# A change to a kernel

A Trainium2 kernel in raw Bass. Each change is traced through the code before it is run; then its result is given, and at the end why.

## The inputs

The reference program's inputs, by name, type and shape:

~~~text
x: float32 [8, 2048, 256]
adj: int32 [2048, 2048]
L0_gnn_Wq: float32 [256, 256]
L0_gnn_bq: float32 [256]
L0_gnn_Wk: float32 [256, 256]
L0_gnn_bk: float32 [256]
L0_gnn_Wv: float32 [256, 256]
L0_gnn_bv: float32 [256]
L0_gnn_Wo: float32 [256, 256]
L0_gnn_bo: float32 [256]
L0_gnn_gamma: float32 [256]
L0_gnn_beta: float32 [256]
L1_gnn_W: float32 [256, 256]
L1_gnn_a: float32 [128]
~~~

## The kernel

This version passes the check below. Parts that the changes do not touch are left out, as marked.

~~~python
import math
from contextlib import ExitStack
import concourse.bass as bass
from concourse import mybir
ALU = mybir.AluOpType
ACT = mybir.ActivationFunctionType
AXIS_FREE = mybir.AxisListType.X
F32 = mybir.dt.float32
F16 = mybir.dt.float16
BF16 = mybir.dt.bfloat16
I32 = mybir.dt.int32
I8 = mybir.dt.int8
F8 = mybir.dt.float8e4
REDUCE_MAX = bass.bass_isa.ReduceOp.max
P = 128
F = 256
FC = F // P
# ... lines 18 to 23 stand in the diff
QG = 512
QT = QG // P
CLIP = 10.0
SCALE = float(DH) ** -0.5
# ... lines 28 to 34 left out
MINUS_DST = 2
RATIO = 3
DMA = 16
def allocators(nc, ctx, phase):
    def sb(name, shape, dt):
        return ctx.enter_context(nc.sbuf_tensor(f"{phase}_{name}", shape, dt))
    def ps(name, shape, dt):
        return ctx.enter_context(nc.psum_tensor(f"{phase}_{name}", shape, dt))
    def sem(name):
        return ctx.enter_context(nc.semaphore(f"{phase}_{name}"))
    return sb, ps, sem
def hold(engine, semaphore, value, held):
    engine.wait_ge(semaphore, value)
    engine.sem_inc(held, 1)
class Scratch:
    def __init__(self, nc, B, N):
        NT = N // P
        self.q = nc.dram_tensor("q_split", [B, PAIRS, 2, P, N], F16, kind="Internal")
        self.k = nc.dram_tensor("k_split", [B, PAIRS, 2, P, N], F16, kind="Internal")
        self.v = nc.dram_tensor("v_split", [B, H, P, NT * 2 * DV], F16, kind="Internal")
# ... lines 55 to 61 stand in the diff
class Constants:
    def __init__(self, nc, ctx, N):
        sb, ps, sem = allocators(nc, ctx, "const")
# ... lines 65 to 71 stand in the diff
        self.minus_half = sb("minus_half", [P, 16], F32)
        self.eps = sb("eps", [P, 16], F32)
        self.exp_bias = sb("exp_bias", [P, 1], F32)
        self.source_bias = sb("source_bias", [P, 1], F32)
        self.edge_bytes = sb("edge_bytes", [P, N // P, N], I8)
    def for_layer0(self, nc, ctx, N):
        sb, ps, sem = allocators(nc, ctx, "layer0")
# ... lines 79 to 85 left out
    def for_layer1(self, nc, ctx, N):
        sb, ps, sem = allocators(nc, ctx, "layer1")
        self.no_edge = sb("no_edge", [P, N], I8)
def prepare_weights(nc, c, w):
    with ExitStack() as ctx:
        sb, ps, sem = allocators(nc, ctx, "weights")
        raw = sb("raw_weights", [P, 4, FC, F], F32)
        a_rows = sb("a_rows", [P, 2, DH], F32)
        product = sb("product", [P, 2, FC * H, DH], F32)
        turned = [ps(f"turned{i}", [P, FC, F], F32) for i in range(4)]
        raw_loaded = sem("raw_loaded")
        w1_loaded = sem("w1_loaded")
# ... lines 98 to 102 left out
        product_ready = sem("product_ready")
        sp_held = sem("sp_held")
        block = ctx.enter_context(nc.Block())
        @block.sync
# ... lines 107 to 113 stand in the diff
            with nc.allow_non_contiguous_dma(reason="two small bias columns"):
                for dst, name in ((c.bq, "bq"), (c.bk, "bk")):
                    sp.dma_start(dst[:], w[name].rearrange("(c p) -> p c", p=P)).then_inc(rows_loaded, DMA)
            hold(sp, rows_loaded, 6 * DMA, sp_held)
        @block.gpsimd
        def _(pool):
            nc.gpsimd.memset(c.minus_half[:], -0.5)
# ... lines 121 to 124 left out
            nc.gpsimd.memset(c.ident[:], 0.0).then_inc(cleared, 1)
# ... lines 126 to 131 left out
        def _(pe):
            pe.wait_ge(raw_loaded, 4 * DMA)
            pe.wait_ge(ident_ready, 1)
            for m in range(4):
                for oc in range(FC):
                    for fc in range(FC):
                        mm = nc.tensor.transpose(turned[m][:, fc, oc * P:(oc + 1) * P],
                                                 raw[:, m, oc, fc * P:(fc + 1) * P], c.ident[:])
                mm.then_inc(turned_ready, 1)
        @block.scalar
        def _(act):
            for m, dst in enumerate((c.wqT, c.wkT, c.wvT, c.woT)):
                act.wait_ge(turned_ready, m + 1)
                nc.scalar.copy(dst[:], turned[m][:]).then_inc(copied, 1)
# ... lines 146 to 163 stand in the diff
def project_layer0(nc, c, s, x, adj, B, N):
    NT = N // P
    STEP = 512
    TT = STEP // P
    ITERATIONS = B * N // (2 * STEP)
    ROWS = NT // ITERATIONS
    assert ROWS * ITERATIONS == NT
    HALF = 8
    HALVES = NT // HALF
    x_steps = x.rearrange("b n f -> (b n) f").rearrange("(i t p) f -> i p t f", p=P, t=TT)
    adj_rows = adj.rearrange("(i p) j -> i p j", p=P)
    STEPS = N // STEP
    assert STEPS % 2 == 0
    with ExitStack() as ctx:
        sb, ps, sem = allocators(nc, ctx, "project")
        x_in = [sb(f"x_in{i}", [P, TT, F], F32) for i in range(2)]
# ... lines 180 to 190 left out
        x_loaded = [sem(f"x_loaded{i}") for i in range(2)]
# ... lines 192 to 201 left out
        ones_ready = sem("ones_ready")
# ... lines 203 to 208 left out
        sp_held = sem("sp_held")
# ... lines 210 to 222 left out
            def batch(b, last):
                for st in range(STEPS):
                    i = st % 2
                    if not (last and st + 2 >= STEPS):
                        load_x(b, st + 2)
                    for q, (r, half) in turns.items():
                        row = ROWS * (STEPS // 2 * b + st // 2) + r
                        if q // 2 == i and half == 0 and not (isinstance(row, int) and row == NT - 1):
                            hold(sp, adj_coded, row + 2, sp_held)
                            load_adj(row + 1)
                    for m in range(2 * PAIRS):
                        hold(sp, low_ready, 2 + 2 * PAIRS * (STEPS * b + st) + m + 1, sp_held)
                        dst = (s.q, s.k)[m // PAIRS][bass.ds(b, 1), m % PAIRS, :, :, st * STEP:(st + 1) * STEP]
                        sp.dma_start(dst.rearrange("o s p w -> p (o s) w"), split[i][m][:]
                                     ).then_inc(split_stored[i], DMA)
                    hold(sp, v_split, STEPS * b + st + 1, sp_held)
                    wide = TT * 2 * DV
                    dst = s.v[bass.ds(b, 1), :, :, st * wide:(st + 1) * wide]
                    sp.dma_start(dst.rearrange("o h p w -> p (o h) w"),
                                 v_out[i][:].rearrange("p (h t) s d -> p h (t s d)", h=H)).then_inc(v_stored[i], DMA)
                    wide = TT * DV
                    dst = s.v32[bass.ds(b, 1), :, :, st * wide:(st + 1) * wide]
                    sp.dma_start(dst.rearrange("o h p w -> p (o h) w"),
                                 v_sum[i][:].rearrange("p (h t) d -> p h (t d)", h=H)).then_inc(v_stored[i], DMA)
# ... lines 247 to 388 left out
def attend_layer0(nc, c, s, B, N):
    NQ, NCH = N // QG, N // CHUNK
# ... lines 391 to 393 left out
    UNITS = BODY_UNITS * PAIR_COUNT
    GROUPS = 2 * NQ
    NT = N // P
    S_RING, P_RING, O_RING = 2, 8, 4
# ... lines 398 to 401 left out
    with ExitStack() as ctx:
        sb, ps, sem = allocators(nc, ctx, "attend0")
# ... lines 404 to 406 left out
        values = [sb(f"values{i}", [P, NT, 2, DV], F16) for i in range(2)]
# ... lines 408 to 412 left out
        scaled = sb("scaled", [P, NCH * QT, DH], F32)
        context = [sb(f"context{i}", [P, QT, DH], F32) for i in range(2)]
        s_ps = [ps(f"s_ps{i}", [P, KT, QG], F32) for i in range(S_RING)]
        o_ps = [ps(f"o_ps{i}", [P, QT, P], F32) for i in range(O_RING)]
# ... lines 417 to 431 left out
        sp_held = sem("sp_held")
# ... lines 433 to 470 left out
            def batch(b, last):
                for h in range(H):
                    for g in range(NQ):
                        if g == 0 and not (last and h == H - 1):
                            load_head(b, h + 1)
                        store_group(b, h, g)
# ... lines 477 to 606 left out
        def _(pool):
# ... lines 608 to 650 left out
            pool.sem_inc(group_free, 2)
            iteration(0, last=False)
            with pool.Fori(1, PAIR_COUNT - 1) as it:
                iteration(it, last=False)
            iteration(PAIR_COUNT - 1, last=True)
def finish_layer0(nc, c, s, x, B, N):
# ... lines 657 to 951 stand in the diff
    BLOCKS = COLS // P
    MM = 512
    with ExitStack() as ctx:
        sb, ps, sem = allocators(nc, ctx, "prepare1")
        edge = sb("edge_all", [P, B, NT, 2 * H], F32)
# ... lines 957 to 963 left out
        rows = sb("src_rows_sb", [P, BLOCKS, P], F32)
        ones = sb("ones16", [P, P], BF16)
        rows_ps = ps("rows_ps", [P, BLOCKS, P], F32)
        degree = ps("degree", [P, N], F32)
        loaded = sem("edge_loaded")
# ... lines 969 to 971 left out
        dve_step = sem("dve_step")
# ... lines 973 to 975 left out
        ones_ready = sem("ones_ready")
# ... lines 977 to 980 left out
        stored = sem("stored")
        sp_held = sem("sp_held")
# ... lines 983 to 1027 left out
        def _(dve):
# ... lines 1029 to 1049 left out
            nc.vector.tensor_scalar(c.no_edge[:], degree[:], 0.0, ONE_IN_F8, ALU.is_equal, ALU.mult).then_inc(no_edge_ready, 1)
            dve.wait_ge(no_edge_ready, 1)
def attend_layer1(nc, c, s, out, B, N):
    NT = N // P
    TH = NT // 2
    PAIR = 2
    UNITS = NT // PAIR
    BODY_UNITS = H * UNITS
    S_RING, G_RING = 4, 4
# ... lines 1059 to 1063 left out
    LEVELS = NT.bit_length() - 1
    PREP_STEPS = 5 + LEVELS
    assert BODY_UNITS % S_RING == 0 and BODY_UNITS % G_RING == 0 and H * BANKS % PSUM_BANKS == 0 and B > 2
    with ExitStack() as ctx:
# ... lines 1068 to 1074 stand in the diff
        total = sb("total", [P, TH, DV], F32)
        total_high = [sb(f"total_high{i}", [P, DV], BF16) for i in range(2)]
        total_low = [sb(f"total_low{i}", [P, DV], F16) for i in range(2)]
        sign = [sb(f"sign{i}", [P, PAIR, N], I8) for i in range(S_RING)]
        positive = [sb(f"positive{i}", [P, PAIR, N], I8) for i in range(G_RING)]
        negative = [sb(f"negative{i}", [P, PAIR, N], I8) for i in range(G_RING)]
        sums = [sb(f"sums{i}", [P, NT, DV], F32) for i in range(2)]
        inverse = sb("inverse", [P, NT], F32)
        hidden = sb("hidden", [P, NT, F], F32)
        x1 = [sb(f"x1_{k}", [P, TH, F], F32) for k in range(2)]
        work = [sb(f"work{k}", [P, TH, F], F32) for k in range(2)]
        stats = [sb(f"stats{k}", [P, TH, 6], F32) for k in range(2)]
        moments = [sb(f"moments{k}", [P, TH, 2], F32) for k in range(2)]
        var_eps = [sb(f"var_eps{k}", [P, TH], F32) for k in range(2)]
        rstd = [sb(f"rstd{k}", [P, TH], F32) for k in range(2)]
        shift = [sb(f"shift{k}", [P, TH], F32) for k in range(2)]
        acc = [ps(f"acc{k}", [P, BANK_T, 2, DV], F32) for k in range(PSUM_BANKS)]
        src_loaded = [sem(f"src_loaded{i}") for i in range(2)]
        head_loaded = [sem(f"head_loaded{i}") for i in range(2)]
        x1_loaded = [sem(f"x1_loaded{k}") for k in range(2)]
        prep_step = sem("prep_step")
# ... lines 1096 to 1107 left out
        mid_ready = sem("mid_ready")
        stats_ready = sem("stats_ready")
        moments_ready = sem("moments_ready")
        variance_ready = sem("variance_ready")
        held = sem("held")
        rstd_ready = sem("rstd_ready")
        shift_ready = sem("shift_ready")
        normed = sem("normed")
        stored = [sem(f"out_stored{k}") for k in range(2)]
        sp_held = sem("sp_held")
# ... lines 1118 to 1124 left out
        def _(sp):
            def load_head(b, h):
                head = H * b + h
                bb, hh = (b, h) if h < H else (b + 1, h - H)
                i = hh % 2
                counted = isinstance(head, int)
# ... lines 1131 to 1137 stand in the diff
                sp.dma_start(factors[hh][:].rearrange("p k t -> p (k t)"), at).then_inc(head_loaded[i], DMA)
                if not (counted and head < 2):
                    hold(sp, sign_ready, NT * (head - 1), sp_held)
                at = s.src[bass.ds(head * NT, NT), :].rearrange("t p -> (t p)").partition_broadcast(P)
                sp.dma_start(src_row[i][:], at).then_inc(src_loaded[i], DMA)
            def half_of(t, b, k):
                return t[bass.ds(b, 1), k * TH * P:(k + 1) * TH * P, :].rearrange("o (t p) f -> p (o t) f", p=P)
            def load_x1(b, k):
                if not (isinstance(b, int) and b == 0):
                    hold(sp, normed, 2 * b + k + 1, sp_held)
                sp.dma_start(x1[k][:], half_of(s.x1, b, k)).then_inc(x1_loaded[k], DMA)
            def store_out(b, k):
                hold(sp, normed, 2 + 2 * b + k + 1, sp_held)
                sp.dma_start(half_of(out, b, k), work[k][:]).then_inc(stored[k], DMA)
            def batch(b, first=False, last=False):
                for h in range(H):
                    if not (last and h == H - 1):
                        load_head(b, h + 1)
                    if h == H - 1 and not first:
                        for k in range(2):
                            store_out(b - 1, k)
                            load_x1(b, k)
# ... lines 1160 to 1174 left out
            def take_rstd(b, k):
                pool.wait_ge(moments_ready, 2 + 2 * b + k + 1)
                nc.gpsimd.tensor_tensor(var_eps[k][:], moments[k][:, :, 1], c.eps[:, 0:TH], ALU.add
                                        ).then_inc(variance_ready, 1)
                pool.wait_ge(variance_ready, 2 * b + k + 1)
                nc.gpsimd.tensor_tensor(rstd[k][:], var_eps[k][:], c.minus_half[:, 0:TH], ALU.pow
                                        ).then_inc(rstd_ready, 1)
# ... lines 1182 to 1245 left out
            def batch(b, first=False):
                for u in range(BODY_UNITS):
                    h, q = u // UNITS, u % UNITS
                    for j2 in range(PAIR):
                        take_sign(b, u, j2)
                        if h == H - 1 and not first:
                            t = PAIR * q + j2
                            norm(b - 1, t // TH, t % TH)
                    if u in EXP_AFTER and not first:
                        exponential(b - 1, EXP_AFTER.index(u))
# ... lines 1256 to 1264 left out
        def _(dve):
# ... lines 1266 to 1279 left out
            def multiply(b, h, side):
                head = H * b + h
                i = h % 2
                if side == 0:
                    dve.wait_ge(head_loaded[i], 2 * DMA * loads_of(b, h))
                    if not (isinstance(head, int) and head < 2):
                        dve.wait_ge(matrices_free, G_RING + UNITS * (head - 1))
# ... lines 1287 to 1293 stand in the diff
            def take_low(b, h):
                dve.wait_ge(prep_step, PREP_STEPS * (H * b + h) + 3)
                nc.vector.tensor_tensor(low[h % 2][:], product[:], high[h % 2][:], ALU.subtract
                                        ).then_inc(prep_step, 1)
            def add_values(b, h, level):
# ... lines 1299 to 1301 left out
                else:
                    dve.wait_ge(prep_step, PREP_STEPS * (H * b + h) + 4 + level)
                    pairs = total[:, 0:width, :], total[:, width:2 * width, :]
                nc.vector.tensor_tensor(total[:, 0:width, :], *pairs, ALU.add).then_inc(prep_step, 1)
            def split_total(b, h, part):
                head = H * b + h
                i = h % 2
                dve.wait_ge(prep_step, PREP_STEPS * head + 4 + LEVELS + part)
                if part == 0:
                    nc.vector.tensor_copy(total_high[i][:], total[:, 0, :]).then_inc(prep_step, 1)
# ... lines 1312 to 1363 left out
            def take_moments(b, k):
                hold(dve, stats_ready, 2 * b + k + 1, held)
                hold(dve, shift_ready, 2 * b + k + 1, held)
                for t in range(TH):
                    last = nc.vector.bn_aggr(moments[k][:, t, :], stats[k][:, t, :])
                last.then_inc(moments_ready, 1)
# ... lines 1370 to 1427 left out
            def batch(b, first=False, last=False):
                for u in range(BODY_UNITS):
                    take_positive(b, u)
                    if u > 0:
                        take_negative(b, u - 1)
                        extras(b, u - 1, first, last)
                take_negative(b, BODY_UNITS - 1)
                extras(b, BODY_UNITS - 1, first, last)
# ... lines 1436 to 1453 left out
def program(nc, x, adj, weights, out):
    B, N, _ = x.shape
# ... lines 1456 to 1484 left out
~~~

## The check

Each version is built for the chip and then run in the instruction-level simulator with its race detector on. The run must end, and the outputs must be finite and agree with the reference within bounds. A version can fail by a data race, a semaphore race, a deadlock, NaN or inf, wrong values, a read of memory that it has not written, or a refusal by the build. The simulator fills memory that was never written with NaN and refuses most reads of bytes that still belong to an earlier tile.

## Change 1, to the kernel above

~~~diff
--- before.py
+++ after.py
@@ -18,6 +18,7 @@
 H = 4
 DH = F // H
 DV = DH + 1
+VW = DH + 2
 PAIRS = H // 2
 CHUNK = 256
 KT = CHUNK // P
@@ -55,7 +56,7 @@
         self.v32 = nc.dram_tensor("v_whole", [B, H, P, NT * DV], F32, kind="Internal")
         self.ctx = nc.dram_tensor("context", [B, N, F], F32, kind="Internal")
         self.x1 = nc.dram_tensor("x_layer1", [B, N, F], F32, kind="Internal")
-        self.v1 = nc.dram_tensor("v1_ones", [B, H, P, NT * DV], F32, kind="Internal")
+        self.v1 = nc.dram_tensor("v1_ones", [B, H, P, NT * (VW + 1)], F32, kind="Internal")
         self.e = nc.dram_tensor("edge_terms", [B, P, NT * 2 * H], F32, kind="Internal")
         self.src = nc.dram_tensor("src_rows", [B * H * NT, P], F32, kind="Internal")
         self.factors = nc.dram_tensor("factors", [B, H, P, FACTORS * NT], F32, kind="Internal")
@@ -65,7 +66,7 @@
         self.ident = sb("ident", [P, P], F32)
         self.ident16 = sb("ident16", [P, P], BF16)
         self.woT = sb("woT", [P, FC, F], F32)
-        self.w1 = sb("w1", [P, FC, F + 2 * H], F32)
+        self.w1 = sb("w1", [P, FC, H, VW], F32)
         self.bo = sb("bo", [P, F], F32)
         self.gamma = sb("gamma", [P, F], F32)
         self.beta = sb("beta", [P, F], F32)
@@ -107,7 +108,9 @@
         def _(sp):
             for m, name in enumerate(("Wq", "Wk", "Wv", "Wo")):
                 sp.dma_start(raw[:, m], w[name].rearrange("(c p) f -> p c f", p=P)).then_inc(raw_loaded, DMA)
-            sp.dma_start(c.w1[:, :, 0:F], w["W"].rearrange("(c p) f -> p c f", p=P)).then_inc(w1_loaded, DMA)
+            for fc in range(FC):
+                sp.dma_start(c.w1[:, fc, :, 2:VW], w["W"][fc * P:(fc + 1) * P, :].rearrange("p (h d) -> p h d", h=H)
+                             ).then_inc(w1_loaded, DMA)
             sp.dma_start(a_rows[:].rearrange("p s d -> p (s d)"), w["a"].partition_broadcast(P)).then_inc(w1_loaded, DMA)
             for dst, name in ((c.bv, "bv"), (c.bo, "bo"), (c.gamma, "gamma"), (c.beta, "beta")):
                 sp.dma_start(dst[:], w[name].partition_broadcast(P)).then_inc(rows_loaded, DMA)
@@ -146,18 +149,17 @@
             act.wait_ge(copied, 4)
         @block.vector
         def _(dve):
-            dve.wait_ge(w1_loaded, 2 * DMA)
-            heads = c.w1[:, :, 0:F].rearrange("p c (h d) -> p c h d", h=H)
+            dve.wait_ge(w1_loaded, (1 + FC) * DMA)
             for s in range(2):
                 for fc in range(FC):
                     last = nc.vector.tensor_tensor(
-                        product[:, s, fc * H:(fc + 1) * H, :], heads[:, fc],
+                        product[:, s, fc * H:(fc + 1) * H, :], c.w1[:, fc, :, 2:VW],
                         a_rows[:, s:s + 1, :].to_broadcast([P, H, DH]), ALU.mult)
             last.then_inc(product_ready, 1)
             dve.wait_ge(product_ready, 1)
             for s in range(2):
                 for fc in range(FC):
-                    nc.vector.tensor_reduce(c.w1[:, fc, F + s * H:F + (s + 1) * H],
+                    nc.vector.tensor_reduce(c.w1[:, fc, :, s],
                                             product[:, s, fc * H:(fc + 1) * H, :], AXIS_FREE,
                                             ALU.add).then_inc(product_ready, 1)
             dve.wait_ge(product_ready, 1 + 2 * FC)
@@ -657,295 +659,345 @@
     NT = N // P
     TILES = NT // 2
     CHUNKS = TILES // 2
-    V1 = F + 2 * H
+    HALVES = 2 * B
+    V1 = H * VW
     with ExitStack() as ctx:
         sb, ps, sem = allocators(nc, ctx, "finish0")
         context = [sb(f"context_in{i}", [P, TILES, F], F32) for i in range(2)]
-        x_in = [sb(f"x_in{i}", [P, TILES, F], F32) for i in range(2)]
+        x_in = [sb(f"x_in{i}", [P, TILES, F], F32) for i in range(3)]
         x_res = [sb(f"x_res{i}", [P, TILES, F], F32) for i in range(2)]
+        x_mid = [sb(f"x_mid{i}", [P, TILES, F], F32) for i in range(2)]
         x_out = [sb(f"x_out{i}", [P, TILES, F], F32) for i in range(2)]
         contextT = [sb(f"contextT{i}", [P, FC, 2, P], F32) for i in range(2)]
-        outT = [sb(f"outT{i}", [P, CHUNKS, FC, 2, P], F32) for i in range(2)]
-        v1 = [sb(f"v1_{i}", [P, H, TILES, DV], F32) for i in range(2)]
-        edge = [sb(f"edge{i}", [P, TILES, 2 * H], F32) for i in range(2)]
-        stats = sb("stats", [P, TILES, 6], F32)
-        moments = sb("moments", [P, 2, TILES, 2], F32)
-        var_eps = sb("var_eps", [P, 2, TILES], F32)
-        rstd = sb("rstd", [P, 2, TILES], F32)
+        outT = sb("outT", [P, CHUNKS, FC, 2, P], F32)
+        v1 = [sb(f"v1_{i}", [P, H, TILES, VW + 1], F32) for i in range(2)]
+        edge = [sb(f"edge{i}", [P, TILES, 2, H], F32) for i in range(2)]
+        ones = sb("ones16", [P, P], BF16)
+        bo_part = [sb(f"bo_part{i}", [P, F], BF16) for i in range(3)]
+        bo_rest = [sb(f"bo_rest{i}", [P, F], F32) for i in range(2)]
+        bo_rows = sb("bo_rows", [P, F], BF16)
+        stats = [sb(f"stats{i}", [P, TILES, 6], F32) for i in range(2)]
+        moments = [[sb(f"moments{norm}_{i}", [P, TILES, 2], F32) for i in range(2)] for norm in range(2)]
+        var_eps = [sb(f"var_eps{i}", [P, TILES], F32) for i in range(2)]
+        rstd = [[sb(f"rstd{norm}_{i}", [P, TILES], F32) for i in range(2)] for norm in range(2)]
+        shift = [[sb(f"shift{norm}_{i}", [P, TILES], F32) for i in range(2)] for norm in range(2)]
         turn_ps = [ps(f"turn_ps{i}", [P, FC, 2, P], F32) for i in range(2)]
         o_ps = [ps(f"proj_ps{i}", [P, 2, F], F32) for i in range(CHUNKS)]
         v1_ps = [ps(f"v1_ps{i}", [P, 512], F32) for i in range(2)]
-        loaded = [sem(f"loaded{i}") for i in range(2)]
+        context_loaded = [sem(f"context_loaded{i}") for i in range(2)]
+        x_loaded = [sem(f"x_loaded{i}") for i in range(3)]
+        constants_ready = sem("constants_ready")
+        bo_step = sem("bo_step")
+        bo_ready = sem("bo_ready")
         turned = sem("turned")
         turned_copied = sem("turned_copied")
         projected = sem("projected")
-        biased = sem("biased")
         added = sem("added")
-        dve_step = sem("dve_step")
-        stats_ready = sem("stats_ready")
-        moments_ready = [sem(f"moments_ready{i}") for i in range(2)]
         shifted = sem("shifted")
+        scaled = sem("scaled")
+        mid_ready = sem("mid_ready")
+        stats_ready = [sem(f"stats_ready{norm}") for norm in range(2)]
+        moments_ready = [sem(f"moments_ready{norm}") for norm in range(2)]
         variance_ready = sem("variance_ready")
-        held = sem("held")
-        rstd_ready = [sem(f"rstd_ready{i}") for i in range(2)]
+        rstd_ready = sem("rstd_ready")
+        shift_ready = [sem(f"shift_ready{norm}") for norm in range(2)]
+        normed = sem("normed")
         out_ready = sem("out_ready")
         out_turned = sem("out_turned")
         out_copied = sem("out_copied")
         v1_projected = sem("v1_projected")
         v1_ready = sem("v1_ready")
-        ones_ready = sem("ones_ready")
-        stored = [sem(f"stored{i}") for i in range(2)]
+        edge_ready = sem("edge_ready")
         x1_stored = [sem(f"x1_stored{i}") for i in range(2)]
-        context_loaded = [sem(f"context_loaded{i}") for i in range(2)]
-        sp_held = sem("sp_held")
+        v1_stored = [sem(f"v1_stored{i}") for i in range(2)]
+        edge_stored = [sem(f"edge_stored{i}") for i in range(2)]
         block = ctx.enter_context(nc.Block())
-        STORES = 2
+        def rows(t, n):
+            at = n % 2 * TILES * P
+            return t[n // 2, at:at + TILES * P, :].rearrange("(t p) f -> p t f", p=P)
         @block.sync
         def _(sp):
-            def load(b, i):
-                rows = slice(i * TILES * P, (i + 1) * TILES * P)
-                if not (isinstance(b, int) and b == 0):
-                    hold(sp, turned, CHUNKS * (2 * b + i - 1), sp_held)
-                at = s.ctx[bass.ds(b, 1), rows, :].rearrange("o (t p) f -> p (o t) f", p=P)
-                sp.dma_start(context[i][:], at).then_inc(context_loaded[i], DMA)
-                if not (isinstance(b, int) and b == 0):
-                    hold(sp, biased, 2 * b + i - 1, sp_held)
-                    hold(sp, shifted, 2 * b + i - 1, sp_held)
-                at = x[bass.ds(b, 1), rows, :].rearrange("o (t p) f -> p (o t) f", p=P)
-                sp.dma_start(x_in[i][:], at).then_inc(loaded[i], DMA)
-            def store_x1(b, i):
-                rows = slice(i * TILES * P, (i + 1) * TILES * P)
-                hold(sp, out_ready, 2 * b + i + 1, sp_held)
-                at = s.x1[bass.ds(b, 1), rows, :].rearrange("o (t p) f -> p (o t) f", p=P)
-                sp.dma_start(at, x_out[i][:]).then_inc(x1_stored[i], DMA)
-            def store_v1(b, i):
-                hold(sp, v1_ready, 2 + TILES * (2 * b + i + 1), sp_held)
-                at = s.v1[bass.ds(b, 1), :, :, i * TILES * DV:(i + 1) * TILES * DV]
-                sp.dma_start(at.rearrange("o h p w -> p (o h) w"), v1[i][:].rearrange("p h t d -> p h (t d)")
-                             ).then_inc(stored[i], DMA)
-                at = s.e[bass.ds(b, 1), :, i * TILES * 2 * H:(i + 1) * TILES * 2 * H]
-                sp.dma_start(at.rearrange("o p w -> (o p) w"), edge[i][:].rearrange("p t e -> p (t e)")
-                             ).then_inc(stored[i], DMA)
+            def load(n):
+                if n >= 2:
+                    sp.wait_ge(turned, CHUNKS * (n - 1))
+                sp.dma_start(context[n % 2][:], rows(s.ctx, n)).then_inc(context_loaded[n % 2], DMA)
+                if n >= 3:
+                    sp.wait_ge(mid_ready, n - 2)
+                sp.dma_start(x_in[n % 3][:], rows(x, n)).then_inc(x_loaded[n % 3], DMA)
+            def store_x1(n):
+                sp.wait_ge(out_ready, n + 1)
+                sp.dma_start(rows(s.x1, n), x_out[n % 2][:]).then_inc(x1_stored[n % 2], DMA)
+            def store_v1(n):
+                i = n % 2
+                sp.wait_ge(v1_ready, TILES * (n + 1))
+                wide = TILES * (VW + 1)
+                sp.dma_start(s.v1[n // 2, :, :, i * wide:(i + 1) * wide].rearrange("h p w -> p h w"),
+                             v1[i][:].rearrange("p h t d -> p h (t d)")).then_inc(v1_stored[i], DMA)
+                sp.wait_ge(edge_ready, n + 1)
+                wide = TILES * 2 * H
+                sp.dma_start(s.e[n // 2, :, i * wide:(i + 1) * wide],
+                             edge[i][:].rearrange("p t s h -> p (t s h)")).then_inc(edge_stored[i], DMA)
+            for n in range(2):
+                load(n)
+            for n in range(HALVES):
+                if n + 2 < HALVES:
+                    load(n + 2)
+                if n >= 2:
+                    store_x1(n - 2)
+                if n >= 3:
+                    store_v1(n - 3)
+            for n in range(HALVES - 2, HALVES):
+                store_x1(n)
+            for n in range(HALVES - 3, HALVES):
+                store_v1(n)
             for i in range(2):
-                sp.sem_inc(stored[i], STORES * DMA)
-                sp.sem_inc(x1_stored[i], DMA)
-            load(0, 0)
-            load(0, 1)
-            def batch(b):
-                load(b + 1, 0)
-                store_x1(b, 0)
-                if not isinstance(b, int):
-                    store_v1(b - 1, 1)
-                load(b + 1, 1)
-                store_x1(b, 1)
-                store_v1(b, 0)
-            batch(0)
-            with sp.Fori(1, B - 1) as b:
-                batch(b)
-            store_x1(B - 1, 0)
-            store_v1(B - 2, 1)
-            store_x1(B - 1, 1)
-            store_v1(B - 1, 0)
-            store_v1(B - 1, 1)
-            for i in range(2):
-                hold(sp, stored[i], STORES * DMA * (B + 1), sp_held)
-                hold(sp, x1_stored[i], DMA * (B + 1), sp_held)
+                sp.wait_ge(x1_stored[i], B * DMA)
+                sp.wait_ge(v1_stored[i], B * DMA)
+                sp.wait_ge(edge_stored[i], B * DMA)
         @block.gpsimd
         def _(pool):
-            last = None
+            nc.gpsimd.memset(ones[:], 1.0)
             for i in range(2):
-                last = nc.gpsimd.memset(v1[i][:, :, :, DH:DV], 1.0)
-            last.then_inc(ones_ready, 1)
-            def add_bo(b, i):
-                b, i = b + i // 2, i % 2
-                pool.wait_ge(loaded[i], DMA * (b + 1))
-                if not (isinstance(b, int) and b == 0):
-                    pool.wait_ge(dve_step, 2 * (2 * b + i) - 2)
-                nc.gpsimd.tensor_tensor(x_res[i][:], x_in[i][:],
-                                        c.bo[:].unsqueeze(1).to_broadcast([P, TILES, F]), ALU.add
-                                        ).then_inc(biased, 1)
-            def add_beta(b, i):
-                b, i = b + i // 2, i % 2
-                pool.wait_ge(x1_stored[i], DMA * (b + 1))
-                if not (isinstance(b, int) and b == 0 and i == 0):
-                    pool.wait_ge(out_turned, CHUNKS * (2 * b + i))
-                nc.gpsimd.tensor_tensor(x_out[i][:], x_in[i][:],
-                                        c.beta[:].unsqueeze(1).to_broadcast([P, TILES, F]), ALU.add
-                                        ).then_inc(shifted, 1)
-            def take_rstd(b, i, norm):
-                count = 2 * (2 * b + i) + norm + 1
-                pool.wait_ge(moments_ready[norm], 2 * b + i + 1)
-                nc.gpsimd.tensor_tensor(var_eps[:, norm], moments[:, norm, :, 1], c.eps[:, 0:TILES], ALU.add
+                last = nc.gpsimd.memset(v1[i][:, :, :, VW:VW + 1], 1.0)
+            last.then_inc(constants_ready, 1)
+            def take_rstd(n, norm):
+                i = n % 2
+                pool.wait_ge(moments_ready[norm], n + 1)
+                nc.gpsimd.tensor_tensor(var_eps[norm][:], moments[norm][i][:, :, 1], c.eps[:, 0:TILES], ALU.add
                                         ).then_inc(variance_ready, 1)
-                pool.wait_ge(variance_ready, count)
-                nc.gpsimd.tensor_tensor(rstd[:, norm], var_eps[:, norm], c.minus_half[:, 0:TILES], ALU.pow
-                                        ).then_inc(rstd_ready[norm], 1)
-            def half(b, i, bo=True, beta=True):
-                take_rstd(b, i, 0)
-                if beta:
-                    add_beta(b, i + 1)
-                take_rstd(b, i, 1)
-                if bo:
-                    add_bo(b, i + 2)
-            add_bo(0, 0)
-            add_beta(0, 0)
-            add_bo(0, 1)
-            with pool.Fori(0, B - 1) as b:
-                for i in range(2):
-                    half(b, i)
-            half(B - 1, 0, bo=False)
-            half(B - 1, 1, bo=False, beta=False)
+                pool.wait_ge(variance_ready, count[0] + 1)
+                if n >= 2:
+                    pool.wait_ge((normed, out_ready)[norm], TILES * (n - 1) if norm == 0 else n - 1)
+                nc.gpsimd.tensor_tensor(rstd[norm][i][:], var_eps[norm][:], c.minus_half[:, 0:TILES], ALU.pow
+                                        ).then_inc(rstd_ready, 1)
+                pool.wait_ge(rstd_ready, count[0] + 1)
+                nc.gpsimd.scalar_tensor_tensor(out=shift[norm][i][:], in0=moments[norm][i][:, :, 0], scalar=-1.0,
+                                               in1=rstd[norm][i][:], op0=ALU.mult, op1=ALU.mult
+                                               ).then_inc(shift_ready[norm], 1)
+                count[0] += 1
+            def copy_edges(n):
+                i = n % 2
+                pool.wait_ge(v1_ready, TILES * (n + 1))
+                if n >= 2:
+                    pool.wait_ge(edge_stored[i], DMA * (n // 2))
+                nc.gpsimd.tensor_copy(edge[i][:], v1[i][:, :, :, 0:2].rearrange("p h t s -> p t s h")
+                                      ).then_inc(edge_ready, 1)
+            count = [0]
+            for n in range(HALVES + 1):
+                if n < HALVES:
+                    take_rstd(n, 0)
+                if n >= 3:
+                    copy_edges(n - 3)
+                if n >= 1:
+                    take_rstd(n - 1, 1)
+            for n in range(HALVES - 2, HALVES):
+                copy_edges(n)
         @block.tensor
         def _(pe):
-            def front(b, i):
-                half = 2 * b + i
-                pe.wait_ge(context_loaded[i], DMA * (b + 1))
+            def front(n):
+                i = n % 2
+                pe.wait_ge(context_loaded[i], DMA * (n // 2 + 1))
                 def turn(k):
-                    if k >= 2:
-                        pe.wait_ge(turned_copied, CHUNKS * half + k - 1)
+                    count = CHUNKS * n + k
+                    if count >= 2:
+                        pe.wait_ge(turned_copied, count - 1)
+                    if k < 2 and n >= 4:
+                        pe.wait_ge(out_copied, CHUNKS * (n - 3) - 1 + k)
                     for fc in range(FC):
                         for t in range(2):
                             mm = nc.tensor.transpose(turn_ps[k % 2][:, fc, t, :],
                                                      context[i][:, 2 * k + t, fc * P:(fc + 1) * P], c.ident[:])
                     mm.then_inc(turned, 1)
                 def project(k):
-                    pe.wait_ge(turned_copied, CHUNKS * half + k + 1)
-                    if not (isinstance(half, int) and half == 0):
-                        pe.wait_ge(added, CHUNKS * (half - 1) + k + 1)
+                    if n >= 1:
+                        pe.wait_ge(added, CHUNKS * (n - 1) + k + 1)
                     for t in range(2):
+                        nc.tensor.matmul(o_ps[k][:, t, :], ones[:], bo_rows[:], start=True, stop=False)
+                        if t == 0:
+                            pe.wait_ge(turned_copied, CHUNKS * n + k + 1)
                         for fc in range(FC):
                             mm = nc.tensor.matmul(o_ps[k][:, t, :], contextT[k % 2][:, fc, t, :],
-                                                  c.woT[:, fc, :], start=fc == 0, stop=fc == FC - 1)
+                                                  c.woT[:, fc, :], start=False, stop=fc == FC - 1)
                     mm.then_inc(projected, 1)
                 turn(0)
                 for k in range(CHUNKS):
                     if k + 1 < CHUNKS:
                         turn(k + 1)
                     project(k)
-            def back(b, i):
-                half = 2 * b + i
-                pe.wait_ge(out_ready, half + 1)
+            def back(n):
+                i = n % 2
+                pe.wait_ge(out_ready, n + 1)
                 for k in range(CHUNKS):
-                    if k >= 2:
-                        pe.wait_ge(out_copied, CHUNKS * half + k - 1)
+                    count = CHUNKS * n + k
+                    if k < 2 and n + 3 < HALVES:
+                        pe.wait_ge(turned_copied, CHUNKS * (n + 4) - 1 + k)
+                    else:
+                        pe.wait_ge(out_copied, count - 1)
                     for fc in range(FC):
                         for t in range(2):
                             mm = nc.tensor.transpose(turn_ps[k % 2][:, fc, t, :],
                                                      x_out[i][:, 2 * k + t, fc * P:(fc + 1) * P], c.ident[:])
                     mm.then_inc(out_turned, 1)
                 for t in range(TILES):
-                    pe.wait_ge(out_copied, CHUNKS * half + t // 2 + 1)
-                    pe.wait_ge(v1_ready, TILES * half + t + 1)
+                    pe.wait_ge(out_copied, CHUNKS * n + t // 2 + 1)
+                    if TILES * n + t >= 2:
+                        pe.wait_ge(v1_ready, TILES * n + t - 1)
                     for fc in range(FC):
-                        mm = nc.tensor.matmul(v1_ps[t % 2][:, 0:V1], outT[i][:, t // 2, fc, t % 2, :],
-                                              c.w1[:, fc, :], start=fc == 0, stop=fc == FC - 1)
+                        mm = nc.tensor.matmul(v1_ps[t % 2][:, 0:V1], outT[:, t // 2, fc, t % 2, :],
+                                              c.w1[:, fc, :, :].rearrange("p h d -> p (h d)"),
+                                              start=fc == 0, stop=fc == FC - 1)
                     mm.then_inc(v1_projected, 1)
-            pe.sem_inc(out_turned, CHUNKS)
-            front(0, 0)
-            if B > 1:
-                with pe.Fori(0, B - 1) as b:
-                    front(b, 1)
-                    back(b, 0)
-                    front(b + 1, 0)
-                    back(b, 1)
-            front(B - 1, 1)
-            back(B - 1, 0)
-            back(B - 1, 1)
+            pe.wait_ge(constants_ready, 1)
+            pe.wait_ge(bo_ready, 1)
+            front(0)
+            for n in range(HALVES + 2):
+                if n + 1 < HALVES:
+                    front(n + 1)
+                if n >= 2:
+                    back(n - 2)
         @block.scalar
         def _(act):
-            def front(b, i):
-                half = 2 * b + i
+            def copy_context(n, k):
+                count = CHUNKS * n + k
+                act.wait_ge(turned, count + 1)
+                if count >= 2:
+                    act.wait_ge(projected, count - 1)
+                nc.scalar.copy(contextT[k % 2][:], turn_ps[k % 2][:]).then_inc(turned_copied, 1)
+            def first_norm(n, t):
+                i = n % 2
+                if t == 0:
+                    act.wait_ge(shift_ready[0], n + 1)
+                nc.scalar.activation(x_res[i][:, t, :], x_res[i][:, t, :], ACT.Identity,
+                                     bias=shift[0][i][:, t:t + 1], scale=rstd[0][i][:, t:t + 1]).then_inc(normed, 1)
+            def second_norm(n, t):
+                i = n % 2
+                if t == 0:
+                    act.wait_ge(shift_ready[1], n + 1)
+                    if n >= 2:
+                        act.wait_ge(x1_stored[i], DMA * (n // 2))
+                        act.wait_ge(out_turned, CHUNKS * (n - 1))
+                last = nc.scalar.activation(x_out[i][:, t, :], x_mid[i][:, t, :], ACT.Identity,
+                                            bias=shift[1][i][:, t:t + 1], scale=rstd[1][i][:, t:t + 1])
+                if t == TILES - 1:
+                    last.then_inc(out_ready, 1)
+            def copy_out(n, k):
+                act.wait_ge(out_turned, CHUNKS * n + k + 1)
+                if k == 0 and n >= 1:
+                    act.wait_ge(v1_projected, TILES * n)
+                nc.scalar.copy(outT[:, k], turn_ps[k % 2][:]).then_inc(out_copied, 1)
+            def copy_v1(n, t):
+                i = n % 2
+                act.wait_ge(v1_projected, TILES * n + t + 1)
+                if t == 0 and n >= 2:
+                    act.wait_ge(v1_stored[i], DMA * (n // 2))
+                    act.wait_ge(edge_ready, n - 1)
+                nc.scalar.copy(v1[i][:, :, t, 0:VW], v1_ps[t % 2][:, 0:V1].rearrange("p (h d) -> p h d", h=H)
+                               ).then_inc(v1_ready, 1)
+            act.wait_ge(constants_ready, 1)
+            for k in range(CHUNKS):
+                copy_context(0, k)
+            for n in range(HALVES + 2):
                 for k in range(CHUNKS):
-                    count = CHUNKS * half + k
-                    act.wait_ge(turned, count + 1)
-                    if not (isinstance(count, int) and count < 2):
-                        act.wait_ge(projected, count - 1)
-                    nc.scalar.copy(contextT[k % 2][:], turn_ps[k % 2][:]).then_inc(turned_copied, 1)
-            def back(b, i):
-                half = 2 * b + i
+                    if n + 1 < HALVES:
+                        copy_context(n + 1, k)
+                    if 2 <= n:
+                        for t in range(2):
+                            second_norm(n - 2, 2 * k + t)
                 for k in range(CHUNKS):
-                    act.wait_ge(out_turned, CHUNKS * (half + 1) + k + 1)
-                    nc.scalar.copy(outT[i][:, k], turn_ps[k % 2][:]).then_inc(out_copied, 1)
-                act.wait_ge(stored[i], STORES * DMA * (b + 1))
+                    if n >= 2:
+                        copy_out(n - 2, k)
                 for t in range(TILES):
-                    act.wait_ge(v1_projected, TILES * half + t + 1)
-                    nc.scalar.copy(edge[i][:, t, :], v1_ps[t % 2][:, F:V1])
-                    nc.scalar.copy(v1[i][:, :, t, 0:DH], v1_ps[t % 2][:, 0:F].rearrange("p (h d) -> p h d", h=H)
-                                   ).then_inc(v1_ready, 1)
-            act.wait_ge(ones_ready, 1)
-            act.sem_inc(v1_ready, 2)
-            front(0, 0)
-            if B > 1:
-                with act.Fori(0, B - 1) as b:
-                    front(b, 1)
-                    back(b, 0)
-                    front(b + 1, 0)
-                    back(b, 1)
-            front(B - 1, 1)
-            back(B - 1, 0)
-            back(B - 1, 1)
+                    if n >= 2:
+                        copy_v1(n - 2, t)
+                    if n < HALVES:
+                        first_norm(n, t)
         @block.vector
         def _(dve):
-            def take_moments(half, norm, source):
-                if norm == 0 and not (isinstance(half, int) and half == 0):
-                    dve.wait_ge(moments_ready[1], half)
+            def split_bo():
+                source = c.bo
+                for k in range(3):
+                    nc.vector.tensor_copy(bo_part[k][:], source[:]).then_inc(bo_step, 1)
+                    dve.wait_ge(bo_step, 2 * k + 1)
+                    if k < 2:
+                        nc.vector.tensor_tensor(bo_rest[k][:], source[:], bo_part[k][:], ALU.subtract
+                                                ).then_inc(bo_step, 1)
+                        dve.wait_ge(bo_step, 2 * k + 2)
+                        source = bo_rest[k]
+                nc.vector.tensor_scalar(bo_rows[:], bo_part[0][:], c.ident[:, 0:1], None, ALU.mult
+                                        ).then_inc(bo_step, 1)
+                for k in (1, 2):
+                    dve.wait_ge(bo_step, 5 + k)
+                    nc.vector.scalar_tensor_tensor(out=bo_rows[:], in0=bo_part[k][:], scalar=c.ident[:, k:k + 1],
+                                                   in1=bo_rows[:], op0=ALU.mult, op1=ALU.add
+                                                   ).then_inc((bo_step, bo_ready)[k - 1], 1)
+            def residual(n):
+                i = n % 2
+                dve.wait_ge(x_loaded[n % 3], DMA * (n // 3 + 1))
+                if n >= 2:
+                    dve.wait_ge(mid_ready, n - 1)
+                def add(k):
+                    dve.wait_ge(projected, CHUNKS * n + k + 1)
+                    part = slice(2 * k, 2 * k + 2)
+                    nc.vector.tensor_tensor(x_res[i][:, part, :], o_ps[k][:], x_in[n % 3][:, part, :], ALU.add
+                                            ).then_inc(added, 1)
+                def measure(k):
+                    dve.wait_ge(added, CHUNKS * n + k + 1)
+                    for t in range(2 * k, 2 * k + 2):
+                        last = nc.vector.bn_stats(stats[0][:, t, :], x_res[i][:, t, :])
+                    if k == CHUNKS - 1:
+                        last.then_inc(stats_ready[0], 1)
+                if n >= 1:
+                    dve.wait_ge(moments_ready[0], n)
+                add(0)
+                for k in range(CHUNKS):
+                    if k + 1 < CHUNKS:
+                        add(k + 1)
+                    measure(k)
+            def aggregate(n, norm):
+                i = n % 2
+                dve.wait_ge(stats_ready[norm], n + 1)
+                if n >= 2:
+                    dve.wait_ge(shift_ready[norm], n - 1)
                 for t in range(TILES):
-                    last = nc.vector.bn_stats(stats[:, t, :], source[:, t, :])
-                last.then_inc(stats_ready, 1)
-                hold(dve, stats_ready, 2 * half + 1 + norm, held)
+                    last = nc.vector.bn_aggr(moments[norm][i][:, t, :], stats[norm][:, t, :])
+                last.then_inc(moments_ready[norm], 1)
+            def shift_x(n):
+                dve.wait_ge(added, CHUNKS * (n + 1))
+                nc.vector.tensor_tensor(x_in[n % 3][:], x_in[n % 3][:],
+                                        c.beta[:].unsqueeze(1).to_broadcast([P, TILES, F]), ALU.add
+                                        ).then_inc(shifted, 1)
+            def gain(n):
+                i = n % 2
+                dve.wait_ge(normed, TILES * (n + 1))
+                nc.vector.tensor_tensor(x_res[i][:], x_res[i][:],
+                                        c.gamma[:].unsqueeze(1).to_broadcast([P, TILES, F]), ALU.mult
+                                        ).then_inc(scaled, 1)
+            def add_x(n):
+                i = n % 2
+                dve.wait_ge(scaled, n + 1)
+                dve.wait_ge(shifted, n + 1)
+                if n >= 2:
+                    dve.wait_ge(out_ready, n - 1)
+                nc.vector.tensor_tensor(x_mid[i][:], x_res[i][:], x_in[n % 3][:], ALU.add).then_inc(mid_ready, 1)
+            def measure_mid(n):
+                i = n % 2
+                dve.wait_ge(mid_ready, n + 1)
+                if n >= 1:
+                    dve.wait_ge(moments_ready[1], n)
                 for t in range(TILES):
-                    last = nc.vector.bn_aggr(moments[:, norm, t, :], stats[:, t, :])
-                last.then_inc(moments_ready[norm], 1)
-            def residual(b, i):
-                b, i = b + i // 2, i % 2
-                half = 2 * b + i
-                X = x_res[i]
-                dve.wait_ge(biased, half + 1)
-                for k in range(CHUNKS):
-                    dve.wait_ge(projected, CHUNKS * half + k + 1)
-                    nc.vector.tensor_tensor(X[:, 2 * k:2 * k + 2, :], o_ps[k][:], X[:, 2 * k:2 * k + 2, :],
-                                            ALU.add).then_inc(added, 1)
-                dve.wait_ge(added, CHUNKS * (half + 1))
-                take_moments(half, 0, X)
-            def first_norm(b, i):
-                half = 2 * b + i
-                X, G = x_res[i], x_out[i]
-                dve.wait_ge(moments_ready[0], half + 1)
-                for t in range(TILES):
-                    last = nc.vector.scalar_tensor_tensor(
-                        out=X[:, t, :], in0=X[:, t, :], scalar=moments[:, 0, t, 0:1], in1=c.gamma[:],
-                        op0=ALU.subtract, op1=ALU.mult)
-                last.then_inc(dve_step, 1)
-                dve.wait_ge(dve_step, 2 * half + 1)
-                dve.wait_ge(rstd_ready[0], half + 1)
-                dve.wait_ge(shifted, half + 1)
-                for t in range(TILES):
-                    last = nc.vector.scalar_tensor_tensor(
-                        out=G[:, t, :], in0=X[:, t, :], scalar=rstd[:, 0, t:t + 1], in1=G[:, t, :],
-                        op0=ALU.mult, op1=ALU.add)
-                last.then_inc(dve_step, 1)
-                dve.wait_ge(dve_step, 2 * half + 2)
-                take_moments(half, 1, G)
-            def second_norm(b, i):
-                half = 2 * b + i
-                G = x_out[i]
-                dve.wait_ge(moments_ready[1], half + 1)
-                dve.wait_ge(rstd_ready[1], half + 1)
-                for t in range(TILES):
-                    last = nc.vector.tensor_scalar(G[:, t, :], G[:, t, :], moments[:, 1, t, 0:1],
-                                                   rstd[:, 1, t:t + 1], ALU.subtract, ALU.mult)
-                last.then_inc(out_ready, 1)
-            residual(0, 0)
-            with dve.Fori(0, B - 1) as b:
-                for i in range(2):
-                    first_norm(b, i)
-                    second_norm(b, i)
-                    residual(b, i + 1)
-            first_norm(B - 1, 0)
-            second_norm(B - 1, 0)
-            residual(B - 1, 1)
-            first_norm(B - 1, 1)
-            second_norm(B - 1, 1)
+                    last = nc.vector.bn_stats(stats[1][:, t, :], x_mid[i][:, t, :])
+                last.then_inc(stats_ready[1], 1)
+            split_bo()
+            for n in range(HALVES + 1):
+                if n < HALVES:
+                    residual(n)
+                    aggregate(n, 0)
+                    shift_x(n)
+                if n >= 1:
+                    gain(n - 1)
+                    add_x(n - 1)
+                    measure_mid(n - 1)
+                    aggregate(n - 1, 1)
 def prepare_layer1(nc, c, s, B, N):
     NT = N // P
     COLS = B * H * NT
@@ -1068,7 +1120,8 @@
         sb, ps, sem = allocators(nc, ctx, "attend1")
         src_row = [sb(f"src_row{i}", [P, N], F32) for i in range(2)]
         factors = [sb(f"factors{i}", [P, FACTORS, NT], F32) for i in range(H)]
-        values = [sb(f"values{i}", [P, NT, DV], F32) for i in range(2)]
+        rows = [sb(f"value_rows{i}", [P, NT, VW + 1], F32) for i in range(2)]
+        values = [t[:, :, 2:VW + 1] for t in rows]
         product = sb("product", [P, 2, NT, DV], F32)
         high = [sb(f"high{i}", [P, 2, NT, DV], BF16) for i in range(2)]
         low = [sb(f"low{i}", [P, 2, NT, DV], F16) for i in range(2)]
@@ -1131,7 +1184,7 @@
                 if not (counted and head < 2):
                     hold(sp, split_ready, head - 1, sp_held)
                 at = s.v1[bass.ds(bb, 1), hh].rearrange("o p w -> (o p) w")
-                sp.dma_start(values[i][:].rearrange("p t d -> p (t d)"), at).then_inc(head_loaded[i], DMA)
+                sp.dma_start(rows[i][:].rearrange("p t d -> p (t d)"), at).then_inc(head_loaded[i], DMA)
                 if not (counted and head < H):
                     hold(sp, banks_evicted, PSUM_BANKS + BANKS * (head - H + 1), sp_held)
                 at = s.factors[bass.ds(bb, 1), hh].rearrange("o p w -> (o p) w")
@@ -1287,7 +1340,7 @@
                 factor = factors[h][:, side, :].unsqueeze(2).to_broadcast([P, NT, DV])
                 if side == 0 and not (isinstance(head, int) and head == 0):
                     dve.wait_ge(prep_step, PREP_STEPS * (head - 1) + 4)
-                nc.vector.tensor_tensor(product[:, side], values[i][:], factor, ALU.mult).then_inc(prep_step, 1)
+                nc.vector.tensor_tensor(product[:, side], values[i], factor, ALU.mult).then_inc(prep_step, 1)
             def take_high(b, h):
                 dve.wait_ge(prep_step, PREP_STEPS * (H * b + h) + 2)
                 nc.vector.tensor_copy(high[h % 2][:], product[:]).then_inc(prep_step, 1)
~~~

### Trace

1. Hunks in order.
 - New constant `VW = DH + 2` = 66.
 - DRAM `v1` widens to `VW + 1` = 67 per row.
 - `c.w1` becomes `[P, FC, H, VW]`, still 264 columns per fc.
 - The `W` load is split into FC DMAs on `w1_loaded`; the products and reductions are re-indexed.
 - `finish_layer0` is rewritten and unrolled over HALVES = 2B: `x_in` in three slots, new `x_mid`, single `outT`, `bo` through a bf16 matmul, both norms on the scalar engine, `edge` copied by Pool, new semaphores.
 - `attend_layer1`: `rows` holds 67 per row and `values` is a view `2:VW + 1`.

2. Sizes. Are the PSUM banks enough? `turn_ps` is 2·2·128·4 = 2 KiB, two banks; `o_ps` is 2·256·4 = 2 KiB, CHUNKS banks; `v1_ps` two. None of these counts changed. With N = 2048 (taken as a trial size: NT 16, TILES 8, CHUNKS 4) that is eight banks. SBUF for the phase: eleven 8 KiB tiles (88 KiB), `contextT` 4, `outT` 8, `v1` 17152 bytes, about 5 KiB small; near 122 KiB plus constants with 32 KiB of `edge_bytes`. `attend1` grows by 2·16·2·4 = 256 bytes; its tiles sum to about 161,000 bytes, and with the printed constants about 204,000, against the usable space of about 208 KiB that the Trainium skill's SBUF page gives. More than 5 KiB remains.

3. Weights. `w1_loaded` gets FC + 1 = 3 DMAs, and the wait is `(1 + FC) * DMA`. Columns 2..65 come from DMA, and columns 0 and 1 from `c.w1[:, fc, :, s]` for s = 0, 1; all 66 are written before the block ends, with `product_ready` 1 + 2·FC waited. Column h·66 + s is the old column F + s·H + h.

4. Layouts. Does layer 1 still see 65 values? A row is [2 edge terms, 64 values, 1]. `copy_v1` writes `0:VW` and Pool's memset writes `VW:VW + 1`; the view `2:67` is 65 = DV wide, ending in the one. `edge` rearranged `p h t s -> p t s h` flattens to s·H + h per tile, as before. DRAM rows and the `rows` load are both NT·67 long. The layouts agree.

5. The bias. `bo_step` runs 1..5 through copies and subtractions, 6 on the `tensor_scalar`, 7 on the first accumulate, then `bo_ready`. The waits `5 + k` are 6 and 7, both reached. `bo_rows` has part k on partition k and zero elsewhere, exact in bf16; ones times that gives the sum of three parts. Could the bf16 matmul disturb the sum? It has `start=True`, the fp32 ones have `start=False`. Under the PSUM page's rule the second t's start clears the bank's bits but not its data, after t = 0 has finished. `ones` is ordered by `constants_ready`, which ACT also awaits.

6. The shared `turn_ps` order on PE: front 0,1,2,3, back 0, front 4, back 1, ..., front 7, back 4, 5, 6, 7 (B = 4 as trial). For front(4), k = 0, the last user is back(0) chunk 2; the wait is `CHUNKS * (n - 3) - 1 + k` = 3, that chunk's count. For back(0), k = 0, the last user is front(3) chunk 2, count 15; the wait `CHUNKS * (n + 4) - 1` = 15. back(4): 7 < 8, wait 31, front(7) chunk 2. back(5): `count - 1` = 19, back(4) chunk 2. Every handover is exact.

7. Does the mutual waiting finish? ACT trip n does context copies for n+1 with `second_norm(n-2)`, then `copy_out(n-2)`, then `copy_v1(n-2)` with `first_norm(n)`. The copies need projected(n+1, k-2), so added(n), from DVE trip n's `residual(n)`; that needs `mid_ready` n-1, from DVE trip n-1, whose `gain(n-2)` needs ACT trip n-2. `second_norm(n-2)` needs Pool's `take_rstd(n-2, 1)`, trip n-1, fed by DVE trip n-1. `add_x(n-1)` needs `out_ready` n-2, from ACT trip n-1. No trip waits for its own successor.

8. First trips: n = 0 has ACT copy context 1 while DVE's `residual(0)` frees `o_ps`; `load(2)` waits turned 4, from front(0). `load(3)` waits `mid_ready` 1, which DVE trip 1 reaches without x_in 3. A middle trip, `copy_v1(4)` at ACT trip 6: needs `v1_stored[0]` 2 DMAs (half 2, SP trip 5) and `edge_ready` 3 (Pool trip 5). Both precede.

9. The tail: does SP's final order block? `store_v1(5)` comes after `store_x1(7)`, and `copy_v1(7)` needs that store. `out_ready` 8 comes from `second_norm(7)` earlier in ACT trip 9, and its rstd needs Pool's trip 8, after `copy_edges(5)`, which needs `copy_v1(5)` from ACT trip 7 and the store of half 3. So SP proceeds. The final `B * DMA` matches B halves of each parity.

10. Reuse. `x_in[n % 3]` is reloaded after `mid_ready` n-2, the add_x of n-3. `x_res[i]` is rewritten after add_x(n-2). `x_mid[i]` waits `out_ready` n-1. `x_out` waits both the store and `out_turned` of n-2. `outT` waits `v1_projected` TILES·n. `v1[i]` waits its store and Pool's edge copy. `edge` waits `edge_stored`.

11. Statistics. `stats[norm]` waits `moments_ready` n; `moments` waits `shift_ready` n-1; `rstd` and `shift` wait for the ACT reads of n-2 (`normed` 8·(n-1), or `out_ready` n-1). `var_eps[norm]` is rewritten only after `rstd_ready` of the earlier call. Same-engine reads all have waits: `variance_ready`, `rstd_ready`, `stats_ready`, `added`, `scaled`, `shifted`, `mid_ready`, and `bo_step` in `split_bo`.

12. Semaphore mixing: can two DMAs in flight fill one count? `context_loaded[i]` is raised again only after `turned`, which follows the earlier wait; `x_loaded[n % 3]` after `mid_ready`; `v1_stored` and `edge_stored` are chained through `v1_ready` and `edge_ready`. None overlap at a waited value. The plain waits replace `hold`; a `wait_ge` still precedes each DMA on the SP queue.

13. Operands. `v1_ps`, `o_ps` and `turn_ps` are read by ACT and DVE only; Pool touches SBUF alone. `scalar_tensor_tensor` on Pool is new in the printed lines; the Trainium skill does not say whether that engine takes it, and layer 1's way of forming `shift` is left out. This stays as residual risk.

14. Forecast: nothing found breaks. The riskiest access is the interleaved `turn_ps` ring, closed by `pe.wait_ge(turned_copied, CHUNKS * (n + 4) - 1 + k)` and its counterpart in `turn`. The version is expected to pass, with the Pool instruction as the main doubt.

Verdict before the run: it passes the check (chance of passing: 77 in 100).

### Result

The version was refused by the build.

~~~text
ValueError: I-7595: Engine Pool is invalid for TensorScalarPtr instruction. Must be DVE. A scalar_tensor_tensor runs only on the Vector engine (DVE), and the compiler refuses the program. Use nc.vector.scalar_tensor_tensor
  line 1518, in program: finish_layer0(nc, c, s, x, B, N)
  line 757, in finish_layer0: @block.gpsimd
  line 788, in _: take_rstd(n, 0)
  line 774, in take_rstd: nc.gpsimd.scalar_tensor_tensor(out=shift[norm][i][:], in0=moments[norm][i][:, :, 0], scalar=-1.0,
~~~

## Trying a fix

The build refuses `nc.gpsimd.scalar_tensor_tensor` in `take_rstd`, first reached as `take_rstd(n, 0)`: engine Pool is invalid for its TensorScalarPtr instruction, which must run on DVE. The change added that call to form `shift[norm][i]` as mean times -1.0 times `rstd[norm][i]`. Step 13 left exactly this as its doubt; `split_bo` issues the same kind of instruction on `nc.vector`, where it is allowed, and no other printed Pool line has it. A repair that keeps the product on Pool has to supply it through an instruction Pool takes. `take_rstd` already uses Pool `tensor_tensor`, so two multiplies serve, one by a tensor of -1.0 and one by `rstd`, with a counted wait between them. Moving the product to the vector engine would instead put a new wait for Pool's `rstd` into the order that steps 7 to 9 traced.

~~~diff
--- before.py
+++ after.py
@@ -677,4 +677,5 @@
         bo_rest = [sb(f"bo_rest{i}", [P, F], F32) for i in range(2)]
         bo_rows = sb("bo_rows", [P, F], BF16)
+        minus_one = sb("minus_one", [P, TILES], F32)
         stats = [sb(f"stats{i}", [P, TILES, 6], F32) for i in range(2)]
         moments = [[sb(f"moments{norm}_{i}", [P, TILES, 2], F32) for i in range(2)] for norm in range(2)]
@@ -760,5 +761,7 @@
             for i in range(2):
                 last = nc.gpsimd.memset(v1[i][:, :, :, VW:VW + 1], 1.0)
+            last = nc.gpsimd.memset(minus_one[:], -1.0)
             last.then_inc(constants_ready, 1)
+            pool.wait_ge(constants_ready, 1)
             def take_rstd(n, norm):
                 i = n % 2
@@ -771,8 +774,9 @@
                 nc.gpsimd.tensor_tensor(rstd[norm][i][:], var_eps[norm][:], c.minus_half[:, 0:TILES], ALU.pow
                                         ).then_inc(rstd_ready, 1)
-                pool.wait_ge(rstd_ready, count[0] + 1)
-                nc.gpsimd.scalar_tensor_tensor(out=shift[norm][i][:], in0=moments[norm][i][:, :, 0], scalar=-1.0,
-                                               in1=rstd[norm][i][:], op0=ALU.mult, op1=ALU.mult
-                                               ).then_inc(shift_ready[norm], 1)
+                nc.gpsimd.tensor_tensor(shift[norm][i][:], moments[norm][i][:, :, 0], minus_one[:], ALU.mult
+                                        ).then_inc(rstd_ready, 1)
+                pool.wait_ge(rstd_ready, 2 * (count[0] + 1))
+                nc.gpsimd.tensor_tensor(shift[norm][i][:], shift[norm][i][:], rstd[norm][i][:], ALU.mult
+                                        ).then_inc(shift_ready[norm], 1)
                 count[0] += 1
             def copy_edges(n):
~~~

Every Pool computation in `take_rstd` is now a `tensor_tensor`. `rstd_ready` rises by two a call and only Pool waits on it, at `2 * (count[0] + 1)`. `shift` is first written after the `normed` or `out_ready` wait, and `shift_ready` still rises once, after the read of `moments`. Negation is exact; `minus_one` takes little space. The main risk is a second fault in the large rewrite, which the early refusal hid. Chance of passing: 77 in 100.

The patched version passed the check.

The run confirms that Pool takes the two `tensor_tensor` multiplies, and no second fault showed; the patched version was not run on a chip. The patch cures the fault and keeps the shift on Pool. It gives up the single instruction for one more multiply per call and a start wait on `constants_ready`. That wait was not tested alone, and nor was the doubled `rstd_ready` count. No other printed Pool line needs mending.

## Why change 1 failed

The rule comes from the build's message: a `scalar_tensor_tensor` is accepted only on the Vector engine, whatever its shapes, values and waits. Before the change, `finish_layer0` issued its `scalar_tensor_tensor` lines through `nc.vector` and gave Pool only `memset` and `tensor_tensor`, so none of its lines broke the rule.

On a chip. The build refuses this version, so no program exists and nothing reaches a chip.

The trace in hindsight. Step 13 reached the line and left it as "residual risk", and step 14 forecast a pass with it as the main doubt, so a new pairing of engine and instruction was weighed as if probably legal. The printed code gave a warning: every other Pool compute line shown is a `memset`, `tensor_tensor` or `tensor_copy`, while the old `finish_layer0` and the new `split_bo` issue `scalar_tensor_tensor` on `nc.vector`. That is a pattern, not a proof; the rule itself comes from the message.

Step 12 overstates one point: `load(0)` and `load(1)` issue their DMAs with no `wait_ge` before them in this block, so a wait does not precede each DMA on the SP queue. Their slots have no earlier use in the phase, and the patched version passed with them unchanged. Step 2's 161,000 and 204,000 bytes can be recounted from the printed lines for N = 2048 except for `FACTORS`, whose line is left out; with four factors the sums are 160,936 and 203,888 bytes.

To carry over. When a rewrite moves arithmetic onto Pool, check each instruction kind against the engine it is issued on: a `scalar_tensor_tensor` builds only on the Vector engine, while the `tensor_tensor` multiplies of the patched version build on Pool.
